# A change to a kernel

A Trainium2 kernel in raw Bass. Each change is traced through the code before it is run; then its result is given, and at the end why.

## The inputs

From the reference program:

~~~python
kernel_name = 'mk_prb_d1_jaxref_r8_9037d1'
_drawn_inputs = setup_inputs
def setup_inputs(seed: int=0):
    np.random.seed(seed)
    _w = jnp.asarray
    def _L0_attn_setup():
        import jax, jax.numpy as jnp
        import numpy as np
        EMBED_DIM = 128
        NUM_HEADS = 16
        HEAD_DIM = EMBED_DIM // NUM_HEADS
        BATCH = 2
        SEQ = 256
        NEG_INF = float('-inf')
        key = jax.random.key(seed)
        k1, k2, k3, k4, k5 = jax.random.split(key, 5)
        return {'query': jax.random.normal(k1, (BATCH, SEQ, EMBED_DIM), dtype=jnp.float32), 'key': jax.random.normal(k2, (BATCH, SEQ, EMBED_DIM), dtype=jnp.float32), 'value': jax.random.normal(k3, (BATCH, SEQ, EMBED_DIM), dtype=jnp.float32), 'in_proj_weight': jax.random.normal(k4, (3 * EMBED_DIM, EMBED_DIM), dtype=jnp.float32) * (1.0 / np.sqrt(EMBED_DIM)), 'out_proj_weight': jax.random.normal(k5, (EMBED_DIM, EMBED_DIM), dtype=jnp.float32) * (1.0 / np.sqrt(EMBED_DIM))}
    _L0_attn_in = _L0_attn_setup()
    def _L0_ffn_setup():
        import jax, jax.numpy as jnp
        import numpy as np
        H, I, E_ROUTED, TOP_K = (128, 352, 7, 2)
        B, S = (4, 256)
        def _expert(h, g, u, d):
            return jnp.einsum('...i,hi->...h', jax.nn.silu(h @ g.T) * (h @ u.T), d)
        key = jax.random.key(seed)
        ks = jax.random.split(key, 10)
        sc = 0.02
        return {'x': jax.random.normal(ks[0], (B, S, H), dtype=jnp.float32), 'sg': jax.random.normal(ks[1], (I, H), dtype=jnp.float32) * sc, 'su': jax.random.normal(ks[2], (I, H), dtype=jnp.float32) * sc, 'sd': jax.random.normal(ks[3], (H, I), dtype=jnp.float32) * sc, 'rg': jax.random.normal(ks[4], (E_ROUTED, I, H), dtype=jnp.float32) * sc, 'ru': jax.random.normal(ks[5], (E_ROUTED, I, H), dtype=jnp.float32) * sc, 'rd': jax.random.normal(ks[6], (E_ROUTED, H, I), dtype=jnp.float32) * sc, 'wr': jax.random.normal(ks[7], (E_ROUTED, H), dtype=jnp.float32) * sc, 'rb': jnp.zeros((E_ROUTED,), dtype=jnp.float32)}
    _L0_ffn_in = _L0_ffn_setup()
    _d = {'L0_attn_query': _L0_attn_in['query'], 'L0_attn_key': _L0_attn_in['key'], 'L0_attn_value': _L0_attn_in['value'], 'L0_attn_in_proj_weight': _L0_attn_in['in_proj_weight'], 'L0_attn_out_proj_weight': _L0_attn_in['out_proj_weight'], 'L0_ffn_sg': _L0_ffn_in['sg'], 'L0_ffn_su': _L0_ffn_in['su'], 'L0_ffn_sd': _L0_ffn_in['sd'], 'L0_ffn_rg': _L0_ffn_in['rg'], 'L0_ffn_ru': _L0_ffn_in['ru'], 'L0_ffn_rd': _L0_ffn_in['rd'], 'L0_ffn_wr': _L0_ffn_in['wr'], 'L0_ffn_rb': _L0_ffn_in['rb']}
    _x0 = _d['L0_attn_query']
    _d['L0_attn_query'] = jax.random.normal(jax.random.fold_in(jax.random.key(seed), 1), (16, 256, 128), dtype=_x0.dtype)
    del _x0
    return _d
def setup_inputs(seed=0):
    import zlib
    import numpy as np
    out = dict(_drawn_inputs(seed))
    spreads = {'L0_ffn_rb': (0.0, 0.8)}
    factors = {'L0_ffn_sg': 5.812,
     'L0_ffn_su': 5.644,
     'L0_ffn_sd': 5.678,
     'L0_ffn_rg': 8.0,
     'L0_ffn_ru': 8.0,
     'L0_ffn_rd': 8.0,
     'L0_ffn_wr': 8.0}
    for name, (base, spread) in spreads.items():
        noise = np.random.default_rng([zlib.crc32(name.encode()), seed]).standard_normal(out[name].shape)
        drawn = base * np.exp(spread * noise) if base else spread * noise
        out[name] = jnp.asarray(drawn.astype(out[name].dtype))
    for name, factor in factors.items():
        out[name] = (out[name] * factor).astype(out[name].dtype)
    return out
~~~

## The kernel

This version passes the check below. Parts that the changes do not touch are left out, as marked.

~~~python
from contextlib import ExitStack
import numpy as np
import concourse.bass as bass
from concourse import mybir
F32 = mybir.dt.float32
F32R = mybir.dt.float32r
BF16 = mybir.dt.bfloat16
I32 = mybir.dt.int32
U32 = mybir.dt.uint32
ALU = mybir.AluOpType
ACT = mybir.ActivationFunctionType
AX = mybir.AxisListType
NB, SEQ, EMB = 16, 256, 128
HEADS, HD = 16, 8
QUADS = 4
NQ = NB * QUADS
TILES = NB * SEQ // 128
EXPERTS, INNER = 8, 352
ROUTED, TOPK = EXPERTS - 1, 2
TS = 512
NR = (TOPK * NB * SEQ + ROUTED * (TS - 1)) // TS
NSH = NB * SEQ // TS
NT = NR + NSH
SUB = TS // 128
MT = 3
EARLY = 2
def routed(i):
    return i - EARLY if EARLY <= i < EARLY + NR else None
def shared(i):
    return None if routed(i) is not None else i if i < EARLY else i - NR
def place(c):
    return c if c < EARLY else c + NR
def loaded(i):
    return 0 if i < EARLY else min(i - EARLY, NR) + 1
MIXED = {MT * (EARLY + NR) + u: c for c, u in enumerate((10, 11, 13, 14, 16, 17, 19, 20))}
UPDATED = [0] * (2 * NSH)
for _u in range(NT * MT + 4):
    if _u % MT == 0 and _u >= 2 * MT and shared(_u // MT - 2) is not None:
        UPDATED[shared(_u // MT - 2)] = max(UPDATED) + 1
    if _u in MIXED:
        UPDATED[NSH + MIXED[_u]] = max(UPDATED) + 1
WB = 3 * 128
WC = MT * WB
TPX = EXPERTS * INNER // 128
WT = 3 * 128
N_PREP = 4
GROUP = 4
NG = TILES // GROUP
NK = 6
ROW = EMB + 2
NXG, NYS, NYG = 7, 4, 4
R_MAX = 24
NEG = -1e30
LEAST = -3e38
SCALE = float(HD) ** -0.5
EPS = 1e-5
C_ID, C_MASK, C_LT, C_ONE, C_THR, C_IDX, C_TRI = 0, 128, 256, 384, 388, 396, 396 + NR
C_ROW = C_TRI + ROUTED * ROUTED + 1
C_DEC = C_ROW + TILES
C_ALL = C_DEC + ROUTED
S_IN, S_V, S_R, S_OUT, S_ALL = 0, 256, 384, 392, 520
HEAD = 384
PAIRS = ((0, 1), (2, 3))
# ... lines 64 to 77 left out
def expert_loads(e):
    t, c = divmod((e + 1) % EXPERTS * INNER, 128)
    if c == 0:
        return t, [(t + 2, 0, 96)], (96, 128)
    parts = [(t, c, 128)]
    if c > 32:
        parts.append((t + 3, 0, c - 32))
    return t + 1, parts, (c - 32, c)
LOADED = [sum(16 * (1 + 2 * len(expert_loads(k)[1])) for k in range(e % 2, e + 1, 2)) for e in range(EXPERTS)]
def build(nc, x_d, small_d, rb_d, w_d, const_d, out_d):
    with ExitStack() as ctx:
        def sb(name, shape, dt=F32):
            return ctx.enter_context(nc.sbuf_tensor("sb_" + name, shape, dt))
        def sem(name):
            return ctx.enter_context(nc.semaphore(name))
# ... lines 93 to 106 left out
        wd = nc.dram_tensor("wd", (EXPERTS * 128, 2 * WC), F32).ap()
        xs_d = nc.dram_tensor("xs", (NR * TS, ROW), F32).ap()
        ys_d = nc.dram_tensor("ys", (TOPK * NB * SEQ, EMB), F32).ap()
        qk_d = nc.dram_tensor("qk", (4 * HEADS * 32, 512), F32).ap()
        work = sb("work", [128, 5120])
        ring = sb("ring", [128, 5120], F32R)
        P = [work[:, 1536 * k:1536 * k + 1536] for k in range(2)]
# ... lines 114 to 157 left out
        yg = [[work[:, 1024 * a + 512 * k:1024 * a + 512 * k + 512].rearrange("p (j e) -> p j e", j=SUB)
               for k in range(TOPK)] for a in range(NYG)]
# ... lines 160 to 164 left out
        ps = ctx.enter_context(nc.psum_tensor("ps", [128, 8, 512], F32))
        S = [ps[:, h, 0:HEAD] for h in range(4)]
        T = [ps[:, 4 + h % 2, 0:HEAD] for h in range(4)]
        J, X = ps[:, 6, :], ps[:, 7, :]
        negm = ps[:, PAIRS[1][1], HEAD:HEAD + 8].rearrange("p (h t) -> p h t", t=2)
        TX = [ps[:, 4 + k, 0:256] for k in range(3)]
        VB = [ps[:, 4 + k, 0:272] for k in range(3)]
        G, U, Y = [ps[:, k, :] for k in (0, 1)], [ps[:, k, :] for k in (2, 3)], [ps[:, k, :] for k in (4, 5)]
        XT, YT = ps[:, 6, :], ps[:, 7, :]
# ... lines 174 to 194 left out
        s_yg = [sem(f"s_yg{k}") for k in range(NYG)]
# ... lines 196 to 198 left out
        N_COUNT = (11, 15)
        N_ROUTE = 21
        N_SEND = 23
        STEPS = range(-12, NQ + 3)
        FRONT = {0: range(-12, -8), 2: range(-8, -4), 5: [-4], 7: [-3], 9: [-2], 11: [-1]}
        SENDS = TOPK * TILES
        def sent(n):
            return min(SENDS, max(0, (n - N_SEND + 1) * SENDS // (NQ - 2 - N_SEND)))
        N_TURN = next(n for n in STEPS if sent(n) >= TILES) + 1
        def quad(n):
            return n // 4, n % 4
        def stored(b):
            return 80 * (b // 2 + 1)
        def isq(n):
            return 0 <= n < NQ
        def isb(b):
            return 0 <= b < NB
        def side_out(n):
            return ps[:, n % 4, 256:512] if n < -4 else X[:, 256:512]
        block = ctx.enter_context(nc.Block())
        @block.sync
        def _(sp):
# ... lines 221 to 227 left out
            def load_expert(e):
                if e >= 2:
                    sp.wait_ge(s["wsp"], e - 1)
                else:
                    sp.wait_ge(s["stz"], e + 1)
                whole, parts, _ = expert_loads(e)
                sp.dma_start(blocks[e % 2][:, 0:2, :, :], w_v[:, whole:whole + 2, :, :]).then_inc(s_wld[e % 2], 16)
                for t, a, z in parts:
                    sp.dma_start(blocks[e % 2][:, 2, 0:2, a:z], w_v[:, t, 0:2, a:z]).then_inc(s_wld[e % 2], 16)
                    sp.dma_start(blocks[e % 2][a:z, 2, 2, :], w_v[a:z, t, 2, :]).then_inc(s_wld[e % 2], 16)
            def store_expert(e):
                sp.wait_ge(s["wsp"], e + 1)
                sp.dma_start(wd[128 * e:128 * e + 128, :], wb[e % 3][:, :].bitcast(F32)).then_inc(s_wd[e % 3], 16)
            def heads_rows(b, r, a, z):
                rows = qk_d[b % 4 * 512:b % 4 * 512 + 512, a:z]
                return rows.rearrange("(g x) c -> g x c", x=32)[:, HD * r:HD * r + HD, :]
# ... lines 244 to 247 left out
            for n in STEPS:
# ... lines 249 to 272 left out
                if 0 <= n + 1 < NR:
                    if n == -1:
                        sp.wait_ge(s["ones1"], 1)
                    rows = xs_d[TS * (n + 1):TS * (n + 2), :].rearrange("(p j) e -> p (j e)", j=SUB)
                    sp.dma_start(rows, ones).then_inc(s_zero, 16)
            def load_weights(w):
                if w > NR + 1:
                    return
                if w >= 3:
                    sp.wait_ge(s["dn"], MT * (w - 3 + EARLY))
                if 1 <= w <= NR:
                    e = sp.value_load(etab[0:1, w - 1:w], min_val=0, max_val=ROUTED - 1)
                    rows = wd[bass.ds(e * 128, 128), :]
                else:
                    rows = wd[ROUTED * 128:EXPERTS * 128, :]
                sp.dma_start(wb[w % 3][:, :].bitcast(F32), rows).then_inc(s_wb[w % 3], 16)
            def load_tokens(i):
                if i >= NR:
                    return
                if i >= NXG:
                    k = i - NXG
                    sp.wait_ge(s_ys[k % NYS], SUB * 16 * (k // NYS + 1))
                sp.dma_start(xg[i % NXG], xs_d[TS * i:TS * i + TS, :].rearrange("(p j) e -> p j e", j=SUB))\
                    .then_inc(s_xg[i % NXG], 16)
            def load_results(c):
                if c >= NSH:
                    return
                if c >= NYG:
                    sp.wait_ge(s["ob"], UPDATED[NSH + c - NYG])
                for k in range(TOPK):
                    row = k * NB * SEQ + TS * c
                    sp.dma_start(yg[c % NYG][k], ys_d[row:row + TS, :].rearrange("(p j) e -> p j e", j=SUB))\
                        .then_inc(s_yg[c % NYG], 16)
            sp.wait_ge(s["tabs"], 1)
            for k in range(3):
                sp.wait_ge(s_wd[k], 16 * len(range(k, EXPERTS, 3)))
            for w in range(3):
                load_weights(w)
            sp.wait_ge(s_disp, TOPK * TILES * 16)
            sp.wait_ge(s["lg"], NB)
            for r in range(3):
                load_tokens(r)
            for r in range(NR):
                load_tokens(r + 3)
                load_weights(r + 3)
            for k in range(NYS):
                sp.wait_ge(s_ys[k], SUB * 16 * len(range(k, NR, NYS)))
            for c in range(NYG):
                load_results(c)
            for c in range(NSH):
                load_results(c + NYG)
                sp.wait_ge(s["ob"], max(UPDATED[c], UPDATED[NSH + c]))
                sp.dma_start(out_v[:, SUB * c:SUB * c + SUB, :], x_sb[:, SUB * c:SUB * c + SUB, :]).then_inc(s["out"], 16)
            sp.wait_ge(s["out"], NSH * 16)
        @block.gpsimd
        def _(pool):
            pool.memset(qk_f[:, 0:256], 0.0).then_inc(s["kzero"], 1)
            pool.wait_ge(s_cst, 16)
# ... lines 331 to 333 left out
            pool.memset(ones, 1.0).then_inc(s["ones1"], 1)
            for f in range(5, NB, 2):
                pool.wait_ge(s["rs"], f // 2 + 1)
                for t in (2 * f, 2 * f + 1):
                    last = pool.tensor_scalar(xn_all[:, t, 0:EMB], x_sb[:, t, :], mv[:, t, 0:1], rstd[:, t:t + 1],
                                              ALU.subtract, ALU.mult)
                last.then_inc(s["xp"], 1)
            for k, buf in enumerate(v_sb):
                pool.memset(buf, 0.0).then_inc(s["vz"], 1)
                pool.wait_ge(s["vz"], k + 1)
# ... lines 344 to 366 left out
            def send(k, t):
                pool.indirect_dma_start(out=xs_d, out_offset=bass.IndirectOffsetOnAxis(ap=posu[:, k, t:t + 1], axis=0),
                                        in_=xn_all[:, t, :], in_offset=None).then_inc(s_disp, 16)
            for n in STEPS:
                b, j = quad(n)
# ... lines 372 to 388 left out
                for m in range(sent(n - 1), sent(n)):
                    if m == 0:
                        pool.wait_ge(s["id0"], 1)
                        pool.wait_ge(s["pos"], 1)
                        pool.wait_ge(s_zero, NR * 16)
                    if m == TILES:
                        pool.wait_ge(s["id1"], 1)
                    send(m // TILES, m % TILES)
            def attention_low(c):
                pool.wait_ge(s["oh"], c + 1)
                if c >= 2:
                    pool.wait_ge(s["dn"], MT * place(c - 2) + 1)
                pool.tensor_tensor(ol[c % 2], o_all[:, c * TS:(c + 1) * TS], oh[c % 2].bitcast(F32),
                                   ALU.subtract).then_inc(s["ol"], 1)
            for c in range(EARLY):
                attention_low(c)
            for i in range(NR):
                if i >= NR - 2:
                    attention_low(i - NR + 2 + EARLY)
                pool.wait_ge(s["yo"], i + 1)
                for j in range(SUB):
                    row = xg[i % NXG][:, j, EMB:EMB + 1].bitcast(U32)
                    pool.indirect_dma_start(out=ys_d, out_offset=bass.IndirectOffsetOnAxis(ap=row, axis=0),
                                            in_=yst[i % NYS][:, EMB * j:EMB * j + EMB], in_offset=None,
                                            bounds_check=TOPK * NB * SEQ - 1, oob_is_err=False)\
                        .then_inc(s_ys[i % NYS], 16)
            def pairs(c):
                pool.wait_ge(s_yg[c % NYG], 16 * TOPK * (c // NYG + 1))
                pool.tensor_tensor(yg[c % NYG][0], yg[c % NYG][0], yg[c % NYG][1], ALU.add).then_inc(s["ysum"], 1)
            for c in range(EARLY + 2, NSH + 1):
                if c < NSH:
                    attention_low(c)
                for u, k in MIXED.items():
                    if u // MT == place(c):
                        pairs(k)
        @block.scalar
        def _(act):
            def load_table(k, function):
                act.activation(warm[:, k:k + 1], eps[:, :], function)
            act.wait_ge(s["var0"], 1)
            load_table(0, ACT.Sqrt)
            def deviations(k):
                act.wait_ge(s["var"], 2 * k + 2)
                part = slice(GROUP * k, GROUP * k + GROUP)
                act.activation(std[:, part], mv[:, part, 1], ACT.Sqrt, bias=eps[:, 0:1]).then_inc(s_std, 1)
            def values(f):
                act.wait_ge(s["V"], f + 1)
                both = VB[f % 3].rearrange("p (t c) -> p t c", t=2)
                act.activation(v_all[:, 2 * f:2 * f + 2, :], both[:, :, 0:128], ACT.Copy)
                act.activation(logit[:, :, 2 * f:2 * f + 2], both[:, :, 128:136].rearrange("p t e -> p e t"),
                               ACT.Copy).then_inc(s["lg"], 1)
            def queries(m):
                if isq(m):
                    act.wait_ge(s["Mt"], m + 1)
                    if isq(m - 2):
                        act.wait_ge(s["ST"], 2 * m - 2)
                    act.activation(q4b[m % 2], J[:, 0:256], ACT.Copy).then_inc(s["q4b"], 1)
            def step(n):
                b, j = quad(n)
                if isq(n):
                    for k, pair in enumerate(PAIRS[::-1]):
                        act.wait_ge(s["ST"], 2 * n + k + 1)
                        if isq(n - 2):
                            act.wait_ge(s["PV"], n - 1)
                        part = P[n % 2][:, HEAD * pair[0]:HEAD * pair[0] + 2 * HEAD]
                        act.activation(part.rearrange("p (k h q) -> p h k q", h=2, q=128),
                                       ps[:, 4:6, 0:HEAD].rearrange("p h (k q) -> p h k q", q=128), ACT.Exp,
                                       scale=SCALE).then_inc(s["ex"], 1)
                if j in (0, 1) and isb(b + 3):
                    act.wait_ge(s["pk" if j else "pq"], b + 4)
                    if isb(b + 1):
                        act.wait_ge(s_qd[(b + 1) % 2], stored(b + 1))
                    act.activation(qk_h[(b + 3) % 2][:, 256 * j:256 * j + 256], side_out(n), ACT.Copy)\
                        .then_inc(s["hk" if j else "hq"], 1)
                if j == 2 and isb(b - 1):
                    act.wait_ge(s["tT"], b)
                    if b == 5:
                        act.wait_ge(s_zero, NR * 16)
                    if b == 7:
                        act.wait_ge(s["wsp"], EXPERTS)
                    act.activation(o_all[:, (b - 1) * SEQ:b * SEQ], side_out(n), ACT.Copy).then_inc(s["oT"], 1)
                if isq(n - 1):
                    act.wait_ge(s["PV"], n)
                    if isq(n + 2):
                        act.wait_ge(s["Mt"], n + 3)
                    if isq(n - 2):
                        act.wait_ge(s["T"], n - 1)
                    act.activation(ot[:, :], J[:, 256:512], ACT.Copy).then_inc(s["OT"], 1)
                if n >= 0:
                    queries(n + 2)
                if n == 2:
                    act.wait_ge(s["rt"], 3)
                    act.activation(r_a[:, 0:ROUTED, :], r_b[:, 0:ROUTED, :], ACT.Exp).then_inc(s["rx"], 1)
                if n == NQ - 1:
                    load_table(2, ACT.Silu)
            deviations(0)
            deviations(1)
            def high_tokens(f):
                act.wait_ge(s["xT"], f + 1)
                act.activation(xh_all[:, f * SEQ:(f + 1) * SEQ], TX[f % 3], ACT.Copy).then_inc(s["xh"], 1)
# ... lines 489 to 501 left out
            def attention_high(c):
                if c >= 2:
                    act.wait_ge(s["dn"], MT * place(c - 2) + 1)
                act.activation(oh[c % 2], o_all[:, c * TS:(c + 1) * TS], ACT.Copy).then_inc(s["oh"], 1)
            for n in range(NQ):
# ... lines 507 to 509 left out
            def gate(u):
                act.wait_ge(s["G"], u + 1)
                if u >= 2:
                    act.wait_ge(s["mul"], u - 1)
                act.activation(s_b[u % 2], G[u % 2], ACT.Silu).then_inc(s["s"], 1)
            def high(u):
                act.wait_ge(s["mul"], u + 1)
                if u >= 2:
                    act.wait_ge(s["dn"], u - 1)
                act.activation(hh[u % 2], hf[u % 2], ACT.Copy).then_inc(s["hh"], 1)
            def tokens_high(i):
                r = routed(i)
                if r is None:
                    return
                act.wait_ge(s["xgT"], r + 1)
                if r >= 2:
                    act.wait_ge(s["G"], MT * (i - 1))
                act.activation(xth[r % 2], XT, ACT.Copy).then_inc(s["xth"], 1)
            def result(i):
                act.wait_ge(s["dn"], MT * (i + 1))
                if i >= 2:
                    act.wait_ge(s["YT"], i - 1)
                act.activation(ysb[i % 2], Y[i % 2], ACT.Copy).then_inc(s["Yc"], 1)
            act.wait_ge(s["va"], NB)
            for u in range(NT * MT + 3):
                i, m = u // MT, u % MT
                if u < NT * MT:
                    gate(u)
                if u == 0:
                    step(NQ)
                if u == 4:
                    step(NQ + 2)
                if m == 1 and i + 1 < NT:
                    tokens_high(i + 1)
                if m == 0 and EARLY + NR <= i < NT:
                    attention_high(shared(i))
                if m == 2 and i >= 1:
                    result(i - 1)
                if u < NT * MT:
                    high(u)
        @block.tensor
        def _(pe):
            def mm3(out, wh, wl, xh_, xl_, start, stop):
                pe.matmul(out, wh, xh_, start=start, stop=False, skip_group_check=True)
                pe.matmul(out, wh, xl_, start=False, stop=False, skip_group_check=True)
                return pe.matmul(out, wl, xh_, start=False, stop=stop, skip_group_check=True)
            def values(f):
                pe.wait_ge(s["xl"], f + 1)
                if f == 0:
                    pe.wait_ge(s["split"], 2)
                for t in range(2):
                    cols = slice(f * SEQ + 128 * t, f * SEQ + 128 * t + 128)
                    for k, (lh, w) in enumerate(((xh_all, small_h), (xl_all, small_h), (xh_all, small_l))):
                        last = pe.matmul(VB[f % 3][:, 136 * t:136 * t + 136], lh[:, cols], w[:, S_V:S_R + 8],
                                         start=(t == 0 and k == 0), stop=(k == 2), skip_group_check=True)
                last.then_inc(s["V"], 1)
            def bank_read(n):
                b, j = quad(n)
                if j == 0 and isb(b + 3):
                    pe.wait_ge(s["lq"], b + 4)
                if j == 1 and isb(b + 3):
                    pe.wait_ge(s["lk"], b + 4)
                if j == 2 and isb(b - 1):
                    pe.wait_ge(s["oT"], b)
                if n in N_COUNT:
                    pe.wait_ge(s["cnt"], N_COUNT.index(n) + 1)
            def side(n):
                b, j = quad(n)
                out = side_out(n)
                if j in (0, 1) and isb(b + 3):
                    if n < -4 and isb(b + 2):
                        pe.wait_ge(s["lk" if j else "lq"], b + 3)
                    pe.wait_ge(s["xl"], b + 4)
                    cols, o = slice((b + 3) * SEQ, (b + 4) * SEQ), S_IN + 128 * j
                    mm3(out, small_h[:, o:o + 128], small_l[:, o:o + 128], xh_all[:, cols], xl_all[:, cols],
                        True, True).then_inc(s["pk" if j else "pq"], 1)
                if j == 2 and isb(b - 1):
                    pe.wait_ge(s["nm"], 4 * b)
                    for t in range(2):
                        last = pe.transpose(out[:, 128 * t:128 * t + 128], on[(b - 1) % 2][:, t, :], ident)
                    last.then_inc(s["tT"], 1)
                if n in N_COUNT:
                    pe.wait_ge(s["selb"], 1)
                    pe.wait_ge(s["onesb"], 1)
                    counted = (ones_b, lt_b)[N_COUNT.index(n)]
                    pe.matmul(out[:, 0:ROUTED * TILES], counted[:, :], selb[:, :], start=True, stop=True,
                              skip_group_check=True).then_inc(s["cnts"], 1)
            def rows_of(h):
                return slice(32 * h, 32 * h + 32)
            def t0(n, h):
                k, q = k4[n % NK][rows_of(h), 0:128], q4b[n % 2][rows_of(h), :]
                return pe.matmul(T[h][:, 128:HEAD], k, q, start=True, stop=True, skip_group_check=True)
            def t1(n, h):
                k, q = k4[n % NK][rows_of(h), 128:256], q4b[n % 2][rows_of(h), 128:256]
                return pe.matmul(T[h][:, 0:128], k, q, start=True, stop=True, skip_group_check=True)
            def s1(m, h):
                q, k = q4[m % NK][rows_of(h), 128:256], k4[m % NK][rows_of(h), :]
                return pe.matmul(S[h][:, 0:256], q, k, start=True, stop=False, skip_group_check=True)
            def s0(m, h):
                q, k = q4[m % NK][rows_of(h), 0:128], k4[m % NK][rows_of(h), 0:128]
                return pe.matmul(S[h][:, 256:HEAD], q, k, start=False, stop=False, skip_group_check=True)
            def masked(h):
                out = S[h][:, 128:HEAD].rearrange("p (k c) -> p k c", k=2)
                return pe.matmul(out, ident_b[:, :], mask_b[:, :].unsqueeze(1).to_broadcast([128, 2, 128]),
                                 start=False, stop=True, skip_group_check=True)
            def scores(n, half):
                m = n + 3
                (a, b), (c, d) = PAIRS[half], PAIRS[1 - half]
                if isq(m):
                    pe.wait_ge(s_qk[m % NK], m // NK * 16 + 16)
                    if m:
                        pe.wait_ge(s[("max0", "mx")[half]], m)
                if isq(n):
                    pe.wait_ge(s["q4b"], n + 1)
                    if n or half:
                        pe.wait_ge(s["ex"], 2 * n + half)
                if isq(m):
                    s1(m, a)
                    s1(m, b)
                if isq(n):
                    t0(n, c)
                    t0(n, d)
                if isq(m):
                    s0(m, a)
                    s0(m, b)
                if isq(n):
                    t1(n, c)
                    t1(n, d).then_inc(s["ST"], 1)
                if isq(m):
                    masked(a)
                    masked(b).then_inc(s["S"], 1)
            def maxima(m):
                pe.wait_ge(s["mx"], m + 1)
                if m:
                    pe.wait_ge(s["q4b"], m)
                for t in range(2):
                    pe.matmul(J[:, 128 * t:128 * t + 128], mexp[m % 3][:, 1 - t, :], ident_r[:, :],
                              start=(t == 0), stop=False, skip_group_check=True)
                pe.matmul(J[:, 0:256], ident_r[:, :], q4[m % NK], start=False, stop=True,
                          skip_group_check=True).then_inc(s["Mt"], 1)
# ... lines 650 to 664 left out
            def step(n):
                b, j = quad(n)
                if isq(n) or isq(n + 3):
                    scores(n, 0)
                if isq(n - 2):
                    bank_read(n - 1)
                    pe.wait_ge(s["OT"], n - 1)
                    for t in range(2):
                        last = pe.transpose(X[:, 128 * t:128 * t + 128], ot[:, 128 * t:128 * t + 128], ident)
                    last.then_inc(s["T"], 1)
                if isq(n - 1):
                    sums(n - 1)
                if isq(n) or isq(n + 3):
                    scores(n, 1)
                if n > -4:
                    bank_read(n - 1)
                if isq(n - 2):
                    pe.wait_ge(s["nm"], n - 1)
                side(n)
                if n >= 0 and isq(n + 2):
                    maxima(n + 2)
            def tokens_across(f):
                if f < 4:
                    pe.wait_ge(s["xn"], f + 1)
                elif f % 2:
                    pe.wait_ge(s["xp"], (f - 3) // 2)
                else:
                    pe.wait_ge(s["xn"], 4 + (f - 2) // 2)
                if f >= 3:
                    pe.wait_ge(s["lg"], f - 2)
                for t in range(2):
                    last = pe.transpose(TX[f % 3][:, 128 * t:128 * t + 128], xn_all[:, 2 * f + t, 0:EMB], ident)
                last.then_inc(s["xT"], 1)
            def idle(count):
                for _ in range(count):
                    pe.matmul(X[:, :], busy[:, 0:128], busy[:, :], start=True, stop=True, skip_group_check=True)
# ... lines 701 to 706 left out
            for f in range(NB):
# ... lines 708 to 716 left out
                for n in FRONT.get(f, ()):
# ... lines 718 to 721 left out
                    step(n)
            pe.wait_ge(s["lg"], NB)
            for m in range(2):
                maxima(m)
                idle(3)
            def weights(i):
                k = loaded(i) % 3
                return wb[k][:, 0:WC], wb[k][:, WC:2 * WC]
            def tokens(i):
                r, c = routed(i), shared(i)
                if r is not None:
                    return xth[r % 2], xtl[r % 2]
                return xh_all[:, c * TS:(c + 1) * TS], xl_all[:, c * TS:(c + 1) * TS]
            def half(u, o, k, ev):
                i, m = u // MT, u % MT
                wh, wl = weights(i)
                cols = slice(WB * m + 128 * k, WB * m + 128 * k + 128)
                mm3(o[u % 2], wh[:, cols], wl[:, cols], *tokens(i), True, True).then_inc(s[ev], 1)
            def gate_up(u):
                i, m = u // MT, u % MT
                if m == 0:
                    pe.wait_ge(s_wb[loaded(i) % 3], 16 * (loaded(i) // 3 + 1))
                if m == 0 and routed(i) is not None:
                    pe.wait_ge(s["xth"], routed(i) + 1)
                    pe.wait_ge(s["xtl"], routed(i) + 1)
                if u >= 2:
                    pe.wait_ge(s["mul"], u - 1)
                half(u, U, 1, "U")
                half(u, G, 0, "G")
            for n in range(NQ + 1):
                step(n)
                if n == NQ - 3:
                    pe.wait_ge(s["max0"], NQ)
                    pe.wait_ge(s["mx"], NQ)
                    pe.wait_ge(s_wb[0], 16)
                    half(0, U, 1, "U")
# ... lines 758 to 762 left out
            def down(u):
                i, m = u // MT, u % MT
                y = Y[i % 2]
                if m == 0 and i >= 2:
                    pe.wait_ge(s["Yc"], i - 1)
                c = shared(i)
                if m == 0 and c is not None:
                    pe.wait_ge(s["oh"], c + 1)
                    pe.wait_ge(s["ol"], c + 1)
                    mm3(y, small_h[:, S_OUT:S_OUT + 128], small_l[:, S_OUT:S_OUT + 128],
                        oh[c % 2], ol[c % 2], True, False)
                pe.wait_ge(s["hh"], u + 1)
                pe.wait_ge(s["hl"], u + 1)
                wh, wl = weights(i)
                cols = slice(WB * m + 256, WB * m + 384)
                last = mm3(y, wh[:, cols], wl[:, cols], hh[u % 2], hl[u % 2], m == 0 and c is None, m == MT - 1)
                last.then_inc(s["dn"], 1)
            def tokens_in(i):
                r = routed(i)
                if r is None:
                    return
                pe.wait_ge(s_xg[r % NXG], 16 * (r // NXG + 1))
                if r:
                    pe.wait_ge(s["xtl"], r)
                for k in range(SUB):
                    last = pe.transpose(XT[:, 128 * k:128 * k + 128], xg[r % NXG][:, k, 0:EMB], ident)
                last.then_inc(s["xgT"], 1)
            def result_out(i):
                pe.wait_ge(s["Yc"], i + 1)
                if i:
                    if routed(i - 1) is not None:
                        pe.wait_ge(s["yo"], routed(i - 1) + 1)
                    else:
                        pe.wait_ge(s["ob"], UPDATED[shared(i - 1)])
                for k in range(SUB):
                    last = pe.transpose(YT[:, 128 * k:128 * k + 128], ysb[i % 2][:, 128 * k:128 * k + 128], ident)
                last.then_inc(s["YT"], 1)
            for u in range(NT * MT + 4):
                i, m = u // MT, u % MT
                if 2 <= u < NT * MT:
                    gate_up(u)
                if u == 2:
                    step(NQ + 1)
                    pe.wait_ge(s["ex"], 2 * NQ)
                if u == 4:
                    step(NQ + 2)
                    pe.wait_ge(s["OT"], NQ)
                    pe.wait_ge(s["q4b"], NQ)
                if u == 2 * MT:
                    pe.wait_ge(s["nm"], NQ)
                    pe.wait_ge(s["oT"], NB)
                if m == 1 and i + 1 < NT:
                    tokens_in(i + 1)
                if 2 <= u < NT * MT + 2:
                    down(u - 2)
                if m == 0 and i >= 2:
                    result_out(i - 2)
        @block.vector
        def _(dve):
            def statistics(k):
                part = range(GROUP * k, GROUP * k + GROUP)
                dve.wait_ge(s_in[k], 16)
                for t in part:
                    last = dve.bn_stats(stats[:, t, :], x_sb[:, t, :])
                last.then_inc(s["var"], 1)
                dve.wait_ge(s["var"], 2 * k + 1)
                for t in part:
                    last = dve.bn_aggr(mv[:, t, :], stats[:, t, :])
                last.then_inc(s["var"], 1)
# ... lines 832 to 844 left out
            def routing():
                n = ROUTED
                cnt = 0
                def rt(ins):
                    nonlocal cnt
                    cnt += 1
                    ins.then_inc(s["rt"], 1)
                    dve.wait_ge(s["rt"], cnt)
                def over(ap):
                    return ap.unsqueeze(1).to_broadcast([128, n, TILES])
                def summed(out, ap):
                    rt(dve.tensor_reduce(out, ap[:, 0:n, :].rearrange("p e t -> p t e"), AX.X, ALU.add))
                def largest(out, ap):
                    rt(dve.tensor_reduce(out, ap[:, 0:n, :].rearrange("p e t -> p t e"), AX.X, ALU.max))
                a, b, c = r_a[:, 0:n, :], r_b[:, 0:n, :], r_c[:, 0:n, :]
                best, first, second = m_2[:, 0:n, :], m_0[:, 0:n, :], m_1[:, 0:n, :]
                falling = const[:, C_DEC:C_DEC + n].unsqueeze(2).to_broadcast([128, n, TILES])
                dve.wait_ge(s["lg"], NB)
                dve.wait_ge(s_rb, 16)
                rt(dve.tensor_tensor(a, logit[:, 0:n, :], rb[:, 0:n].unsqueeze(2).to_broadcast([128, n, TILES]), ALU.add))
# ... lines 865 to 939 left out
                rt(dve.tensor_reduce(rt_buf[:, 4, 0:NR], ended, AX.X, ALU.add))
                dve.tensor_scalar(etab[:, :], rt_buf[:, 4, 0:NR], float(n - 1), None, ALU.min).then_inc(s["tabs"], 1)
                yield
            route = routing()
            def step(n):
# ... lines 945 to 948 left out
                def maximum(half):
                    a, b = PAIRS[half]
                    dve.wait_ge(s["S"], 2 * m + half + 1)
                    if half == 0 and m:
                        dve.wait_ge(s["mx"], m)
                    dve.tensor_reduce(blockmax[:, a:b + 1, 0:3],
                                      ps[:, a:b + 1, 0:HEAD].rearrange("p h (k c) -> p h k c", c=128),
                                      AX.X, ALU.max).then_inc(s[("max0", "max1")[half]], 1)
                if isq(m):
                    maximum(0)
                if isq(n - 2):
# ... lines 960 to 962 left out
                    if isq(n - 3):
                        dve.wait_ge(s["nm"], n - 2)
                    dve.reciprocal(rden[:, :, :], view[:, :, :, HD]).then_inc(s["rc"], 1)
                    dve.wait_ge(s["rc"], n - 1)
                    if j9 == 0 and n - 2 >= 8:
                        dve.wait_ge(s["tT"], (n - 2) // 4 - 1)
                    dve.tensor_tensor(on[(n - 2) // 4 % 2][:, :, 32 * j9:32 * j9 + 32].rearrange("p t (h d) -> p t h d", h=4),
                                      view[:, :, :, 0:HD], rden[:, :, :].unsqueeze(3).to_broadcast([128, 2, 4, HD]),
                                      ALU.mult).then_inc(s["nm"], 1)
                if isq(m):
                    maximum(1)
# ... lines 974 to 981 left out
                    dve.tensor_reduce(slots[:, :, :, R_MAX], pairs, AX.X, ALU.max, negate=True)
                    dve.tensor_reduce(negm, pairs, AX.X, ALU.max, negate=True).then_inc(s["mhi"], 1)
                    dve.wait_ge(s["mhi"], m + 1)
                    dve.tensor_tensor(slots[:, :, :, R_MAX + 1], negm, slots[:, :, :, R_MAX].bitcast(F32),
                                      ALU.subtract).then_inc(s["mx"], 1)
                if j in (0, 1) and isb(b + 3):
                    dve.wait_ge(s["hk" if j else "hq"], b + 4)
                    if isb(b + 1):
                        dve.wait_ge(s_qd[(b + 1) % 2], stored(b + 1))
                    part = slice(256 * j, 256 * j + 256)
                    dve.tensor_tensor(qk_l[(b + 3) % 2][:, part], side_out(n), qk_h[(b + 3) % 2][:, part].bitcast(F32),
                                      ALU.subtract).then_inc(s["lk" if j else "lq"], 1)
                if n in N_COUNT:
                    k = N_COUNT.index(n)
# ... lines 996 to 1011 left out
            def low_tokens(f):
                cols = slice(f * SEQ, (f + 1) * SEQ)
                dve.wait_ge(s["xh"], f + 1)
                dve.tensor_tensor(xl_all[:, cols], TX[f % 3], xh_all[:, cols].bitcast(F32), ALU.subtract)\
                    .then_inc(s["xl"], 1)
# ... lines 1017 to 1040 left out
            def tokens_low(i):
                r = routed(i)
                if r is None:
                    return
                dve.wait_ge(s["xth"], r + 1)
                dve.tensor_tensor(xtl[r % 2], XT, xth[r % 2].bitcast(F32), ALU.subtract).then_inc(s["xtl"], 1)
            def product(u):
                dve.wait_ge(s["s"], u + 1)
                dve.wait_ge(s["U"], u + 1)
                if u >= 2:
                    dve.wait_ge(s["hh"], u - 1)
                    dve.wait_ge(s["hl"], u - 1)
                dve.tensor_tensor(hf[u % 2], U[u % 2], s_b[u % 2], ALU.mult).then_inc(s["mul"], 1)
            def low(u):
                dve.wait_ge(s["hh"], u + 1)
                if u >= 2:
                    dve.wait_ge(s["dn"], u - 1)
                dve.tensor_tensor(hl[u % 2], hf[u % 2], hh[u % 2].bitcast(F32),
                                  ALU.subtract).then_inc(s["hl"], 1)
            updates = 0
            def result(i):
                nonlocal updates
                r, c = routed(i), shared(i)
                dve.wait_ge(s["YT"], i + 1)
                if r is not None:
                    if r >= NYS:
                        dve.wait_ge(s_ys[r % NYS], SUB * 16 * (r // NYS))
                    weights = xg[r % NXG][:, :, EMB + 1:ROW].to_broadcast([128, SUB, EMB])
                    dve.tensor_tensor(yst[r % NYS].rearrange("p (j e) -> p j e", j=SUB),
                                      YT.rearrange("p (j e) -> p j e", j=SUB), weights, ALU.mult)\
                        .then_inc(s["yo"], 1)
                else:
                    rows = x_sb[:, SUB * c:SUB * c + SUB, :]
                    if UPDATED[NSH + c] < UPDATED[c]:
                        dve.wait_ge(s["ob"], UPDATED[NSH + c])
                    dve.tensor_tensor(rows, YT.rearrange("p (t e) -> p t e", t=SUB), rows, ALU.add)\
                        .then_inc(s["ob"], 1)
                    updates += 1
                    assert updates == UPDATED[c]
            def mixed(c):
                nonlocal updates
                rows = x_sb[:, SUB * c:SUB * c + SUB, :]
                dve.wait_ge(s["ysum"], c + 1)
                if UPDATED[c] < UPDATED[NSH + c]:
                    dve.wait_ge(s["ob"], UPDATED[c])
                dve.tensor_tensor(rows, yg[c % NYG][0], rows, ALU.add).then_inc(s["ob"], 1)
                updates += 1
                assert updates == UPDATED[NSH + c]
            for u in range(NT * MT + 4):
                i, m = u // MT, u % MT
                if u == 2:
                    step(NQ + 1)
                if u < NT * MT:
                    product(u)
                if m == 1 and i + 1 < NT:
                    tokens_low(i + 1)
                if m == 0 and i >= 2:
                    result(i - 2)
                if u in MIXED:
                    mixed(MIXED[u])
                if u < NT * MT:
                    low(u)
def kernel(**inputs):
    import concourse.bacc as bacc
    from concourse.bass_utils import run_bass_kernel_spmd
    f = {k.split("_", 1)[1]: np.asarray(v) for k, v in inputs.items()}
    gate = np.concatenate([f["ffn_sg"][None], f["ffn_rg"]]).reshape(TPX, 128, EMB).transpose(2, 0, 1)
    up = np.concatenate([f["ffn_su"][None], f["ffn_ru"]]).reshape(TPX, 128, EMB).transpose(2, 0, 1)
    down = np.concatenate([f["ffn_sd"][None], f["ffn_rd"]]).transpose(0, 2, 1).reshape(TPX, 128, EMB)
    w = np.concatenate([gate, up, down.transpose(1, 0, 2)], axis=2)
    small = np.concatenate([f["attn_in_proj_weight"].T, np.pad(f["ffn_wr"], ((0, 1), (0, 0))).T,
                            f["attn_out_proj_weight"].T], axis=1)
    arrays = {
        "x": np.ascontiguousarray(f["attn_query"]),
        "small": np.ascontiguousarray(small),
        "rb": np.pad(f["ffn_rb"], (0, 1)),
        "w": np.ascontiguousarray(w.reshape(128, TPX * WT)),
        "consts": constants(),
    }
    nc = bacc.Bacc("TRN2", target_bir_lowering=False, num_devices=1)
    aps = [nc.dram_tensor(k, a.shape, F32, kind="ExternalInput").ap() for k, a in arrays.items()]
    out = nc.dram_tensor("out", (NB, SEQ, EMB), F32, kind="ExternalOutput").ap()
    build(nc, *aps, out)
    return run_bass_kernel_spmd(nc, [arrays], core_ids=[0]).results[0]["out"]
~~~

## The check

Each version is built for the chip and then run in the instruction-level simulator with its race detector on. The run must end, and the outputs must be finite and agree with the reference within bounds. A version can fail by a data race, a semaphore race, a deadlock, NaN or inf, wrong values, a read of memory that it has not written, or a refusal by the build. The simulator fills memory that was never written with NaN and refuses most reads of bytes that still belong to an earlier tile.

## Change 1, to the kernel above

~~~diff
--- before.py
+++ after.py
@@ -32,13 +32,23 @@
     return c if c < EARLY else c + NR
 def loaded(i):
     return 0 if i < EARLY else min(i - EARLY, NR) + 1
-MIXED = {MT * (EARLY + NR) + u: c for c, u in enumerate((10, 11, 13, 14, 16, 17, 19, 20))}
-UPDATED = [0] * (2 * NSH)
-for _u in range(NT * MT + 4):
-    if _u % MT == 0 and _u >= 2 * MT and shared(_u // MT - 2) is not None:
-        UPDATED[shared(_u // MT - 2)] = max(UPDATED) + 1
-    if _u in MIXED:
-        UPDATED[NSH + MIXED[_u]] = max(UPDATED) + 1
+SUMMED = 3
+ADDS = {9: [(0, 0)], 10: [(1, 0)], 12: [(2, 0), (3, 0)], 13: [(3, 1), (4, 0)], 14: [(4, 1)],
+        15: [(5, 0), (5, 1)], 16: [(6, 0)], 17: [(6, 1)], 18: [(7, 0)], 19: [(7, 1)]}
+def added(u):
+    return ADDS.get(u - MT * (EARLY + NR), ())
+def finished(u):
+    return u // MT - 1 if u % MT == 2 and u > MT else None
+RESULT, ADDED, _n = {}, {}, 0
+for _u in range(NT * MT + 3):
+    if finished(_u) is not None and shared(finished(_u)) is not None:
+        _n += 1
+        RESULT[shared(finished(_u))] = _n
+    for _c, _k in added(_u):
+        _n += 1
+        ADDED[_c, _k] = _n
+def updated(c):
+    return max(ADDED[c, k] for k in range(TOPK) if (c, k) in ADDED)
 WB = 3 * 128
 WC = MT * WB
 TPX = EXPERTS * INNER // 128
@@ -298,7 +308,7 @@
                 if c >= NSH:
                     return
                 if c >= NYG:
-                    sp.wait_ge(s["ob"], UPDATED[NSH + c - NYG])
+                    sp.wait_ge(s["ob"], updated(c - NYG))
                 for k in range(TOPK):
                     row = k * NB * SEQ + TS * c
                     sp.dma_start(yg[c % NYG][k], ys_d[row:row + TS, :].rearrange("(p j) e -> p j e", j=SUB))\
@@ -321,7 +331,7 @@
                 load_results(c)
             for c in range(NSH):
                 load_results(c + NYG)
-                sp.wait_ge(s["ob"], max(UPDATED[c], UPDATED[NSH + c]))
+                sp.wait_ge(s["ob"], max(RESULT[c], updated(c)))
                 sp.dma_start(out_v[:, SUB * c:SUB * c + SUB, :], x_sb[:, SUB * c:SUB * c + SUB, :]).then_inc(s["out"], 16)
             sp.wait_ge(s["out"], NSH * 16)
         @block.gpsimd
@@ -403,8 +413,8 @@
             for c in range(EARLY):
                 attention_low(c)
             for i in range(NR):
-                if i >= NR - 2:
-                    attention_low(i - NR + 2 + EARLY)
+                if i == NR - 1:
+                    attention_low(EARLY)
                 pool.wait_ge(s["yo"], i + 1)
                 for j in range(SUB):
                     row = xg[i % NXG][:, j, EMB:EMB + 1].bitcast(U32)
@@ -415,12 +425,14 @@
             def pairs(c):
                 pool.wait_ge(s_yg[c % NYG], 16 * TOPK * (c // NYG + 1))
                 pool.tensor_tensor(yg[c % NYG][0], yg[c % NYG][0], yg[c % NYG][1], ALU.add).then_inc(s["ysum"], 1)
-            for c in range(EARLY + 2, NSH + 1):
-                if c < NSH:
-                    attention_low(c)
-                for u, k in MIXED.items():
-                    if u // MT == place(c):
-                        pairs(k)
+            attention_low(EARLY + 1)
+            attention_low(EARLY + 2)
+            pairs(0)
+            attention_low(EARLY + 3)
+            pairs(1)
+            pairs(2)
+            attention_low(EARLY + 4)
+            attention_low(EARLY + 5)
         @block.scalar
         def _(act):
             def load_table(k, function):
@@ -533,6 +545,8 @@
             act.wait_ge(s["va"], NB)
             for u in range(NT * MT + 3):
                 i, m = u // MT, u % MT
+                if finished(u) is not None:
+                    result(finished(u))
                 if u < NT * MT:
                     gate(u)
                 if u == 0:
@@ -543,8 +557,6 @@
                     tokens_high(i + 1)
                 if m == 0 and EARLY + NR <= i < NT:
                     attention_high(shared(i))
-                if m == 2 and i >= 1:
-                    result(i - 1)
                 if u < NT * MT:
                     high(u)
         @block.tensor
@@ -573,6 +585,9 @@
                     pe.wait_ge(s["oT"], b)
                 if n in N_COUNT:
                     pe.wait_ge(s["cnt"], N_COUNT.index(n) + 1)
+            def has_side(n):
+                b, j = quad(n)
+                return j in (0, 1) and isb(b + 3) or j == 2 and isb(b - 1) or n in N_COUNT
             def side(n):
                 b, j = quad(n)
                 out = side_out(n)
@@ -669,6 +684,8 @@
                 if isq(n - 2):
                     bank_read(n - 1)
                     pe.wait_ge(s["OT"], n - 1)
+                    if isq(n - 3):
+                        pe.wait_ge(s["nm"], n - 2)
                     for t in range(2):
                         last = pe.transpose(X[:, 128 * t:128 * t + 128], ot[:, 128 * t:128 * t + 128], ident)
                     last.then_inc(s["T"], 1)
@@ -678,7 +695,7 @@
                     scores(n, 1)
                 if n > -4:
                     bank_read(n - 1)
-                if isq(n - 2):
+                if isq(n - 2) and has_side(n):
                     pe.wait_ge(s["nm"], n - 1)
                 side(n)
                 if n >= 0 and isq(n + 2):
@@ -793,11 +810,11 @@
                     if routed(i - 1) is not None:
                         pe.wait_ge(s["yo"], routed(i - 1) + 1)
                     else:
-                        pe.wait_ge(s["ob"], UPDATED[shared(i - 1)])
+                        pe.wait_ge(s["ob"], RESULT[shared(i - 1)])
                 for k in range(SUB):
                     last = pe.transpose(YT[:, 128 * k:128 * k + 128], ysb[i % 2][:, 128 * k:128 * k + 128], ident)
                 last.then_inc(s["YT"], 1)
-            for u in range(NT * MT + 4):
+            for u in range(NT * MT + 3):
                 i, m = u // MT, u % MT
                 if 2 <= u < NT * MT:
                     gate_up(u)
@@ -808,15 +825,15 @@
                     step(NQ + 2)
                     pe.wait_ge(s["OT"], NQ)
                     pe.wait_ge(s["q4b"], NQ)
-                if u == 2 * MT:
-                    pe.wait_ge(s["nm"], NQ)
-                    pe.wait_ge(s["oT"], NB)
                 if m == 1 and i + 1 < NT:
                     tokens_in(i + 1)
                 if 2 <= u < NT * MT + 2:
                     down(u - 2)
-                if m == 0 and i >= 2:
-                    result_out(i - 2)
+                if u == MT + 2:
+                    pe.wait_ge(s["nm"], NQ)
+                    pe.wait_ge(s["oT"], NB)
+                if finished(u) is not None:
+                    result_out(finished(u))
         @block.vector
         def _(dve):
             def statistics(k):
@@ -1071,22 +1088,27 @@
                         .then_inc(s["yo"], 1)
                 else:
                     rows = x_sb[:, SUB * c:SUB * c + SUB, :]
-                    if UPDATED[NSH + c] < UPDATED[c]:
-                        dve.wait_ge(s["ob"], UPDATED[NSH + c])
+                    if updated(c) < RESULT[c]:
+                        dve.wait_ge(s["ob"], updated(c))
                     dve.tensor_tensor(rows, YT.rearrange("p (t e) -> p t e", t=SUB), rows, ALU.add)\
                         .then_inc(s["ob"], 1)
                     updates += 1
-                    assert updates == UPDATED[c]
-            def mixed(c):
+                    assert updates == RESULT[c]
+            def add(c, k):
                 nonlocal updates
                 rows = x_sb[:, SUB * c:SUB * c + SUB, :]
-                dve.wait_ge(s["ysum"], c + 1)
-                if UPDATED[c] < UPDATED[NSH + c]:
-                    dve.wait_ge(s["ob"], UPDATED[c])
-                dve.tensor_tensor(rows, yg[c % NYG][0], rows, ALU.add).then_inc(s["ob"], 1)
+                if c < SUMMED:
+                    dve.wait_ge(s["ysum"], c + 1)
+                else:
+                    dve.wait_ge(s_yg[c % NYG], 16 * TOPK * (c // NYG + 1))
+                if k:
+                    dve.wait_ge(s["ob"], ADDED[c, k - 1])
+                if RESULT[c] < ADDED[c, k]:
+                    dve.wait_ge(s["ob"], RESULT[c])
+                dve.tensor_tensor(rows, yg[c % NYG][k], rows, ALU.add).then_inc(s["ob"], 1)
                 updates += 1
-                assert updates == UPDATED[NSH + c]
-            for u in range(NT * MT + 4):
+                assert updates == ADDED[c, k]
+            for u in range(NT * MT + 3):
                 i, m = u // MT, u % MT
                 if u == 2:
                     step(NQ + 1)
@@ -1094,12 +1116,14 @@
                     product(u)
                 if m == 1 and i + 1 < NT:
                     tokens_low(i + 1)
-                if m == 0 and i >= 2:
-                    result(i - 2)
-                if u in MIXED:
-                    mixed(MIXED[u])
+                if finished(u) is not None:
+                    result(finished(u))
+                for c, k in added(u)[:1]:
+                    add(c, k)
                 if u < NT * MT:
                     low(u)
+                for c, k in added(u)[1:]:
+                    add(c, k)
 def kernel(**inputs):
     import concourse.bacc as bacc
     from concourse.bass_utils import run_bass_kernel_spmd
~~~

### Trace

1. The diff, hunk by hunk.
 - Tables: `MIXED`/`UPDATED` become `SUMMED`, `ADDS`, `added`, `finished`, `RESULT`, `ADDED`, `updated`. `RESULT`, `ADDED` and `updated` are thresholds on `s["ob"]`.
 - SP: `load_results` and the output loop take the new `ob` thresholds (`yg`, `x_sb`).
 - Pool: `attention_low` and `pairs` are reordered (`ol`, `ysum`, `yg`); only c < 3 is summed there.
 - ACT: `result` moves ahead of `gate` (`ysb`, Y banks 4 and 5, `Yc`).
 - PE `step`: a `nm` wait is added before the X transposes, and the later one becomes conditional on `has_side` (bank 7).
 - PE tail: `result_out` moves from m == 0 to m == 2, the `nm`/`oT` waits move from u = 6 to u = 5, and the range is one shorter.
 - DVE: `result` moves likewise; `mixed` becomes `add(c, k)`, one or two adds per chunk into `x_sb`.

2. Constants. NR = (8192 + 3577)//512 = 22, NSH = 8, NT = 30, so 90 units. Units i = 0, 1 are shared 0, 1; i = 2..23 are routed; i = 24..29 are shared 2..7. `finished(u)` gives 0 at u = 5, 1 at u = 8, 28 at u = 89 and 29 at u = 92. `range(93)` reaches 92, so every result is handled on ACT, PE and DVE.

3. The `ob` sequence, from the table loop with offset 72:
 - R0 = 1 (u=5), R1 = 2 (8), R2 = 3 (77), R3 = 4 (80).
 - (0,0) = 5 (81), (1,0) = 6 (82), R4 = 7 (83), (2,0) = 8 and (3,0) = 9 (84), (3,1) = 10 and (4,0) = 11 (85).
 - R5 = 12 and (4,1) = 13 (86), (5,0) = 14 and (5,1) = 15 (87), (6,0) = 16 (88).
 - R6 = 17 and (6,1) = 18 (89), (7,0) = 19 (90), (7,1) = 20 (91), R7 = 21 (92).
 
 DVE issues result, first add, `low`, remaining adds. That is the same order, so the asserts hold. `updated` gives 5, 6, 8, 10, 13, 15, 18, 20 for c = 0..7.

4. Does the conditional `nm` wait leave bank 7 open? The transposes of step n write X[:, 0:256], which DVE read for quad n-3; the new `pe.wait_ge(s["nm"], n - 2)` covers exactly that read. The side writes happen for j in (0,1), j == 2 and n in (11, 15); `has_side` repeats those three conditions, so each still has `nm` >= n-1. Side readers are covered by `bank_read(n - 1)`, which stays. The last step, n = 66, has `pe.wait_ge(s["nm"], 4 * b)` = 64 inside `side`. Bank 7 is ordered in the printed lines.

5. YT is also bank 7, and is now written first at u = 5. The block `if u == MT + 2` waits `nm` >= 64 and `oT` >= 16 just before `result_out(0)`. `nm` 64 comes from DVE `step(NQ + 1)` at u = 2, and `oT` 16 from ACT `step(NQ + 2)` at u = 4, fed by PE's own u = 4. `down(3)` runs ahead of the block, but it writes bank 5, and `ex` >= 128 at u = 2 covers that.

6. Could ACT's earlier `result` form a cycle? At u = 5 it waits `dn` >= 3, which is `down(2)` at PE u = 4; that needs `hh` and `hl` of unit 2, issued at u = 2. PE `gate_up(5)` needs `mul` >= 4, from DVE u = 3. PE `result_out(0)` needs `Yc` 1, and DVE `result(0)` needs `YT` 1 after `down(3)`, whose `hl` 4 came at u = 3. The last trip, u = 92, needs `dn` 90 from `down(89)` at PE u = 91. There is no cycle.

7. Pool order. `attention_low(2)` at i = 21 waits `oh` 3 (ACT u = 72) and `dn` >= 1, before waiting `yo` 22. `down(72)` at PE u = 74 needs `ol` 3, and then `result_out(23)` leads to `yo` 22; this runs forward. `attention_low(3)` needs `oh` 4 (u = 75). `pairs(0)` needs `s_yg[0]` 32, which SP issues once the `s_ys` counts are full, after Pool's last scatter. `pairs(1)` and `pairs(2)` use loads already issued. `attention_low(6)` and `attention_low(7)` follow u = 84 and u = 87. All waits can be met.

8. Are the `yg` slots safe? `load_results(4)` waits `ob` >= 5, after `add(0,0)`; `pairs(0)` precedes that add through `ysum`. `load_results(7)` waits `ob` >= 10, which is (3,1), so both halves of slot 3 have been read. `add(4, k)` waits `s_yg[0]` >= 64, which needs all four loads. Operands are SBUF fp32 on DVE, legal.

9. Successive read-modify-writes of `x_sb` rows on DVE. Does each wait for the one before? `add` waits `ADDED[c, k - 1]` when k > 0, and `RESULT[c]` if that is smaller than its own number. `result` waits only under `if updated(c) < RESULT[c]:`.
 - c = 0..5: the result precedes every add, and each add waits for it.
 - c = 7: 20 < 21, so `result` waits `ob` >= 20.
 - c = 6: (6,0) = 16, R6 = 17, (6,1) = 18. `updated(6)` = 18 is not below 17, so `result(28)` has no `ob` wait, although `add(6, 0)` has already rewritten the same rows, `x_sb[:, 24:28, :]`.

10. Does another wait order `add(6,0)` before `result(28)`? After the add, DVE issues `low(88)` (waits `hh` 89, `dn` 87), `product(89)` (waits `s` 90, `U` 90, `hh` 88, `hl` 88), then waits `YT` >= 29.
 - `YT` 29 is PE `result_out(28)`, which waits `Yc` 29 and `ob` >= RESULT[5] = 12, not 16. Before it on PE, `gate_up(89)` waits `mul` 88 and `down(87)` waits `hl` 88: DVE instructions of u = 87.
 - `Yc` 29 is ACT `result(28)`, after `high(88)`, which waited `mul` 89, i.e. `product(88)`, issued before the add at u = 88.
 - `hh` 89 is that same `high(88)`.
 
 Every chain ends at a DVE instruction issued before `add(6,0)`. The increment to 16 is first awaited on DVE by `add(6, 1)`, after the result. So an add that writes rows 24..27 and a result that reads and writes them are joined by queue position alone.

11. Is queue position enough? The Trainium skill's VectorE page says the DRAIN does not make a same-engine read-after-write safe without a semaphore, though one intervening DVE op removed the staleness it measured; two ops intervene here. The kernel itself waits over similar distances: `product(u)` waits `hl` u-1 before overwriting `hf`, with DVE's own instructions between. The replaced `mixed`/`result` pair also had an `ob` wait in both orders. Values would probably come out right in a simulated run, but no completion order is established.

12. Partly unseen are constants, normal, routing, split_block, step and sums; none is needed for step 10, whose instructions are printed. Weighing: no cycle, refusal or stale `yg` read emerged. The one fault is the missing wait in `result` for chunk 6, whose add 0 falls before and add 1 after the result. It exists on every schedule, at u = 88 and 89. The forecast is a data race on `x_sb` reported between the two DVE adds.

Verdict before the run: it fails with a data race (chance of passing: 10 in 100).

### Result

The version failed with a data race.

~~~text
RaceCondition: Single-core race (core 0)
READ(sb_x_sb) without proper synchronization with prior op WRITE(sb_x_sb) which is DVE instruction #886, but this READ is only synchronized with DVE instructions through #885.
Prior Instruction I-11202 : DVE TensorTensor wait:S[s_yg2]>=64 out=[dt.float32@sb_x_sb_set+3072:[[4096, 128], [1, 512]]] in=[dt.float32@sb_work_set+2048:[[5120, 128], [1, 512]], dt.float32@sb_x_sb_set+3072:[[4096, 128], [1, 512]]] op=AluOpType.add  update:S[s_ob]++1
Current Instruction I-11212 : DVE TensorTensor wait:S[s_YT]>=29 out=[dt.float32@sb_x_sb_set+3072:[[4096, 128], [1, 512]]] in=[dt.float32@ps_set+3584:[[4096, 128], [1, 512]], dt.float32@sb_x_sb_set+3072:[[4096, 128], [1, 512]]] op=AluOpType.add  update:S[s_ob]++1
~~~

## Trying a fix

Steps 9 and 10 found it: the prior write, waiting `s_yg2` for 64, is `add(6, 0)`; the read, waiting `s_YT` for 29, is `result(28)`, both at offset 3072 = 24·128. The result must await the latest earlier add, here `ob` 16, which only `result` can supply.

~~~diff
--- before.py
+++ after.py
@@ -1089,6 +1089,7 @@
                 else:
                     rows = x_sb[:, SUB * c:SUB * c + SUB, :]
-                    if updated(c) < RESULT[c]:
-                        dve.wait_ge(s["ob"], updated(c))
+                    before = [v for (d, _), v in ADDED.items() if d == c and v < RESULT[c]]
+                    if before:
+                        dve.wait_ge(s["ob"], max(before))
                     dve.tensor_tensor(rows, YT.rearrange("p (t e) -> p t e", t=SUB), rows, ALU.add)\
                         .then_inc(s["ob"], 1)
~~~

For chunk 6 the list holds 16, so `result(28)` waits for `add(6, 0)`; `add(6, 1)` already waits for 17. Chunk 7 still waits for 20, and chunks 0 to 5 get no wait. The awaited increment belongs to an earlier DVE instruction, so no cycle arises, and no count changes. The remaining risk is a second fault hidden behind the race, in the moved Pool or bank 7 order; it looks small. Chance of passing: 86 in 100.

The patched version passed the check.

The patched version passed; it was not run on a chip. The patch cures the fault: it adds the one missing wait, and the values awaited for other chunks stay as they were. The split adds stay; only the unordered overlap is given up. The guards in `add` need no change. "which only `result` can supply" is too strong: an `ob` wait for 16 in the DVE loop, after that add and before `result`, would order them too.

## Why change 1 failed

The deciding rule, from the message and the Trainium skill's VectorE page, is that queue position on DVE does not order a read after a write. Before the change each chunk had one `mixed`, so comparing its number with the result's covered both orders.

Harm on a chip is not run and unsettled: the page reports staleness removed by one intervening DVE op, and `low(88)` and `product(89)` intervene.

The trace in hindsight. The forecast was right, and by the real cause: steps 9 and 10 decided it, and step 10's last ordered instruction, `product(88)`, fits the limit in the message. Recounted: NR 22, the 21 `ob` numbers, the `YT`, `Yc`, `hh` and `hl` thresholds and the unit numbers agree with the code.

Step 11's estimate that values would probably come out right was not tested, since the run stopped at the race. The result settles whether two intervening ops satisfy the checker: they do not. The patched version, with the same bank 7 waits and Pool order, supports steps 4 to 8.

Some counts in steps 4 to 7 rest on left-out lines: the DVE read of bank 7 through `view`, the `cnt` increments that `bank_read` awaits, and the first two `oh` increments behind `oh` 3 at u = 72. Step 4's "Bank 7 is ordered in the printed lines" therefore says too much. The missing wait of step 9 is printed, and so are the chains of step 10, apart from the matmuls of unit 1 that the `U` count includes.

To carry over. When one update of a buffer is split into several placed on both sides of another update, check that each is ordered after its immediate predecessor, by its own wait or through a chain of waits; a guard that compares only with the latest of them drops the wait for an earlier one when the latest comes after the other update.
